# A change to a kernel

A Trainium2 kernel in raw Bass. Each change is traced through the code before it is run; then its result is given, and at the end why.

## The inputs

The reference program's inputs, by name, type and shape:

~~~text
x: float32 [8, 112, 512]
ctx_2048: float32 [8, 375, 512]
mask_BxS2_ik0: int32 [8, 375]
L0_xattn_ln1_w: float32 [512]
L0_xattn_ln1_b: float32 [512]
L0_xattn_ln2_w: float32 [512]
L0_xattn_ln2_b: float32 [512]
L0_xattn_maa_x: float32 [512]
L0_xattn_maa_w: float32 [512]
L0_xattn_maa_k: float32 [512]
L0_xattn_maa_v: float32 [512]
L0_xattn_maa_r: float32 [512]
L0_xattn_maa_g: float32 [512]
L0_xattn_maa_w1: float32 [512, 160]
L0_xattn_maa_w2: float32 [5, 32, 512]
L0_xattn_time_decay: float32 [512]
L0_xattn_decay_w1: float32 [512, 64]
L0_xattn_decay_w2: float32 [64, 512]
L0_xattn_faaaa: float32 [32, 16, 1]
L0_xattn_Wr: float32 [512, 512]
L0_xattn_Wk: float32 [512, 512]
L0_xattn_Wv: float32 [512, 512]
L0_xattn_Wg: float32 [512, 512]
L0_xattn_Wo: float32 [512, 512]
L0_xattn_gn_w: float32 [512]
L0_xattn_gn_b: float32 [512]
L0_xattn_fmaa_k: float32 [512]
L0_xattn_fmaa_r: float32 [512]
L0_xattn_fWk: float32 [512, 512]
L0_xattn_fWr: float32 [512, 512]
L0_xattn_fWv: float32 [512, 512]
L1_xattn_q_w: float32 [512, 512]
L1_xattn_q_b: float32 [512]
L1_xattn_kv_w: float32 [512, 1024]
L1_xattn_kv_b: float32 [1024]
L1_xattn_out_w: float32 [512, 512]
L1_xattn_out_b: float32 [512]
L1_xattn_postnorm_w: float32 [512]
L1_xattn_mlp_w1: float32 [512, 2048]
L1_xattn_mlp_b1: float32 [2048]
L1_xattn_mlp_w2: float32 [2048, 512]
L1_xattn_mlp_b2: float32 [512]
~~~

## The kernel

This version passes the check below. Parts that the changes do not touch are left out, as marked.

~~~python
from contextlib import ExitStack
import concourse.bass as bass
from concourse import mybir
F32 = mybir.dt.float32
F32R = mybir.dt.float32r
I32 = mybir.dt.int32
ALU = mybir.AluOpType
ACT = mybir.ActivationFunctionType
AX = mybir.AxisListType
P = 128
B, T, C = 8, 112, 512
NT = C // P
# ... lines 13 to 21 left out
FF = 4 * C
NF = FF // P
# ... lines 24 to 38 left out
BIG = ["Wv", "Wk", "Wr", "Wg", "Wo", "fWk", "fWr", "fWv", "kw", "vw", "qw", "ow"]
def build(nc, a, out):
    with ExitStack() as ctx:
# ... lines 42 to 74 left out
        FRONT, RAW, TAIL, ROOM_F, ROOM_S, ROOM_T, ROOM_E = 0, 8192, 16384, 24576, 31520, 40128, 47928
# ... lines 76 to 91 left out
        tail = view("tail", TAIL, [P, 4, NT, C])
        W = {n: front[:, i] for i, n in enumerate(BIG[0:4])}
        W.update({n: tail[:, i] for i, n in enumerate(BIG[4:8])})
        W.update({n: raw_w[:, i] for i, n in enumerate(BIG[8:12])})
# ... lines 96 to 167 left out
        lt_hi = room_t.take("lt_hi", [P, NT, T], F32R)
        w1 = view("w1", TAIL, [P, NF, NT, P])
        w2 = view("w2", FRONT + WORDS, [P, NF, C])
        room = Room(ROOM_F, lt_at)
        h1_hi = room.take("h1_hi", [P, B, NT, T], F32R)
        h1_lo = view("h1_lo", h1_at, [P, B, NT, T], F32R)
        w1_hi = [room.take(f"w1_hi{i}", [P, NT, P], F32R) for i in range(2)]
        w1_lo = [room.take(f"w1_lo{i}", [P, NT, P], F32R) for i in range(2)]
        hid, hid_lo, hid_hi = [], [], []
        for i in range(2):
            if i == 1:
                room = Room(hi1_at, hi1_at + NT * PAD)
            at = room.at
            hid.append(room.take(f"hid{i}", [P, BC * T]))
            hid_lo.append(view(f"hid_lo{i}", at, [P, BC * T], F32R))
        hid_hi = [room.take(f"hid_hi{i}", [P, BC * T], F32R) for i in range(2)]
        b1v = room.take("b1v", [P, NF])
        room = Room(ROOM_E, END)
        w2_hi = [room.take(f"w2_hi{i}", [P, C], F32R) for i in range(2)]
        w2_lo = [room.take(f"w2_lo{i}", [P, C], F32R) for i in range(2)]
        lat_all = room.take("lat_all", [T, BC, C])
        b2_rows = ob_rows
        bank = [ctx.enter_context(nc.psum_tensor(f"bank{i}", [P, 512], F32)) for i in range(8)]
        def tiles(i):
            return bank[i][:, 0:NT * T].rearrange("p (k t) -> p k t", k=NT)
        own_bank, mean_bank, var_bank = bank[5][:, 0:T], bank[5][:, 0:T], bank[4][:, 0:T]
        dec_bank = bank[1][:, 0:T]
# ... lines 195 to 201 stand in the diff
            a_ready s0_put s_ready prod_ready yacc_ready d1_ready dt_ready d2_ready w_exp decay_ready
            ruk_ready rkp_ready y1_ready y_ready gmean gcen gsq gvar gsd grstd yn_ready
            ya_ready yg_ready wo_ready x2_ready st2 mv2 ve2 rstd2 x2n_ready xcT_ready xc_ready sxc_ready xk_ready
            kkp_ready rrp_ready kk_relu kk_ready ffn_ready rrt_ready ffg lat_ready latT_ready latc_ready
            lat_stored latc_stored st1 mv1 ve1 rstd1 init_pool init_dve vbo_ready ob_ready
            wsplit_hi wsplit cx_loaded0 cx_loaded1 cx_hi_ready cx_ready kv_ready kv_kept qp_ready qt_ready
            mask_loaded0 mask_loaded1 mask_eq pad_ready s_done masked probs pt_ready pt_kept pvh rinv ri_ready ri_kept
            ao_ready lt_hi_ready lt_ready op_ready lat_back latob_ready x1_ready ve3 rstd3 x1n_ready h1T_ready h1_ready
            w1_loaded w2_loaded b1_loaded b2_loaded lat_back0 lat_back1 lat_back2 lat_back3 latb2_ready hp_ready
            hid_ready mo_ready h1_hi_ready h1_lo_ready w1_hi_ready w1_ready w2_hi_ready w2_ready hid_hi_ready
            hid_split step_done y2_ready out_stored0 out_stored1 out_stored2 out_stored3""".split()
        s = {n: sem(n) for n in names}
        def wait(engine, name, count):
            if count > 0:
                engine.wait_ge(s[name], count)
        def real(*sequences):
            return all(0 <= i < B for i in sequences)
        def kv_bank(b, n):
            return n % 2 if b == 0 else HID_BANK[n % 2]
        block = ctx.enter_context(nc.Block())
        @block.sync
        def _(sp):
            sp.dma_start(x_f[:, :], a["x"][0]).then_inc(s["xf_loaded"], 16)
            sp.dma_start(vec[:], a["vec"]).then_inc(s["vec_loaded"], 16)
            sp.dma_start(shifts[:], a["shifts"]).then_inc(s["vec_loaded"], 16)
            for dst, src in ((maa1, "maa1"), (dec1, "dec1"), (dec2, "dec2")):
                sp.dma_start(dst[:], a[src]).then_inc(s["const_loaded"], 16)
            sp.dma_start(maa2[:, 0, :], a["maa2"][0:P, :]).then_inc(s["const_loaded"], 16)
# ... lines 230 to 236 stand in the diff
                c, half, n = i // 2, i % 2, b * NCH + i
                wait(sp, "yacc_ready", (n - NBUF) // 2 + 1)
                src = v_scratch[b, c * P:(c + 1) * P, :].rearrange("(h a) t -> h a t", a=S)
                src = src[:, half * VS:(half + 1) * VS, :].rearrange("h a t -> h (a t)")
                sp.dma_start(scan[n % NBUF][:, :, :].rearrange("p a t -> p (a t)"),
                             src.unsqueeze(1).broadcast_to([HT, S, VS * T])
                             ).then_inc(s[f"vb_loaded{n % NBUF}"], 16)
            def late_weights():
                sp.dma_start(x_t[:, :], a["x"][0]).then_inc(s["xt_loaded"], 16)
                rows_of = a["wbig"][:, 4].rearrange("(h j k) m n -> j m h k n", j=NT, k=NT)
                for j in range(NT):
                    for m in range(NT):
                        p = j * H + m * HT
                        sp.dma_start(W["Wo"][p:p + HT, :, :], rows_of[j, m]).then_inc(s["wlate_loaded"], 16)
                with nc.allow_non_contiguous_dma(reason="two vectors, once"):
                    for i, n in enumerate(("gn_w", "gn_b")):
                        of = a["vec"][:, VECS.index(n)].rearrange("(h j k) m -> j m h k", j=NT, k=NT)
                        for j in range(NT):
# ... lines 255 to 261 stand in the diff
                sp.dma_start(ob_rows[:, :], a["out_b"].broadcast_to([T, C])).then_inc(s["ob_loaded"], 16)
            def load_context(b):
                p = b % 2
                if b >= 2:
                    wait(sp, "kv_ready", (b - 1) * NPC)
                    wait(sp, "qp_ready", b - 1)
                elif b == 1:
                    wait(sp, "d2_ready", B)
                    wait(sp, "pg_ready", B)
                    wait(sp, "pad_ready", 2)
                wait(sp, "latc_stored", 16 * (b + 1))
                sp.dma_start(cx[p][:, :, T:NKEY], a["ctxt"][b]).then_inc(s[f"cx_loaded{p}"], 16)
                sp.dma_start(cx[p][:, :, 0:T], latc_scratch[b]).then_inc(s[f"cx_loaded{p}"], 16)
            def load_mask(b):
                if b >= 2:
                    wait(sp, "masked", (b - 1) * NH)
                else:
                    wait(sp, "pad_ready", 4 + b)
                sp.dma_start(mask_i[b % 2][:, :], a["mask"][b:b + 1, :].broadcast_to([T, NCTX])
                             ).then_inc(s[f"mask_loaded{b % 2}"], 16)
            def load_latents(b):
                if b:
                    wait(sp, "h1T_ready", b)
                sp.dma_start(lat_in[:, :], lat_scratch[b]).then_inc(s["lat_back"], 16)
            def period(i):
                before, a_, b, d = i - 2, i - 1, i, i + 1
                if real(before):
                    wait(sp, "lat_ready", before + 1)
                    sp.dma_start(lat_scratch[before], lat[:, :]).then_inc(s["lat_stored"], 16)
                    wait(sp, "latc_ready", before + 1)
                    sp.dma_start(latc_scratch[before], latc[:, :, :]).then_inc(s["latc_stored"], 16)
                if real(d + 1):
                    wait(sp, "xn_ready", d + 1)
                    sp.dma_start(x_f[:, :], a["x"][d + 1]).then_inc(s["xf_loaded"], 16)
                if real(b):
                    chunk(b, 6)
                    chunk(b, 7)
                if real(a_, a_ + 1):
                    wait(sp, "x2_ready", a_ + 1)
                    sp.dma_start(x_t[:, :], a["x"][a_ + 1]).then_inc(s["xt_loaded"], 16)
                if real(d):
                    wait(sp, "vt_ready", d + 1)
                    by_quad = v_scratch[d].rearrange("(h j k) t -> j h k t", j=NT, k=NT)
                    for j in range(NT):
                        sp.dma_start(by_quad[j], vt[j * H:(j + 1) * H, :, 0:T]).then_inc(s["v_stored"], 16)
                    wait(sp, "v_stored", 16 * NT * (d + 1))
                    for n in range(NBUF):
                        chunk(d, n)
# ... lines 310 to 315 stand in the diff
                    attention_weight(i - 1)
                elif i == 1 + NT:
                    output_bias()
                    wait(sp, "pad_ready", 1)
                    load_context(0)
# ... lines 321 to 329 stand in the diff
                if real(b + 2):
                    load_context(b + 2)
                    load_mask(b + 2)
            wait(sp, "kv_ready", B * NPC)
            wait(sp, "qp_ready", B)
            sp.dma_start(w2[:, :, :], a["w2"]).then_inc(s["w2_loaded"], 16)
            load_latents(B - 1)
            sp.dma_start(b1v[:, :], a["b1"]).then_inc(s["b1_loaded"], 16)
            for b in range(BC):
                sp.dma_start(lat_all[:, b, :], lat_scratch[b]).then_inc(s[f"lat_back{b}"], 16)
            wait(sp, "latob_ready", B)
            sp.dma_start(b2_rows[:, :], a["b2"].broadcast_to([T, C])).then_inc(s["b2_loaded"], 16)
            for b in range(B):
                sp.wait_ge(s["y2_ready"], b + 1)
                sp.dma_start(out[b], lat_all[:, b % BC, :]).then_inc(s[f"out_stored{b % BC}"], 16)
                if b < BC:
                    sp.wait_ge(s[f"out_stored{b % BC}"], 16)
                    sp.dma_start(lat_all[:, b % BC, :], lat_scratch[b + BC]).then_inc(s[f"lat_back{b % BC}"], 16)
            for b in range(BC):
                sp.wait_ge(s[f"out_stored{b}"], 16 * B // BC)
        @block.gpsimd
        def _(pool):
            g = nc.gpsimd
            g.memset(ident[:, :], 0.0).then_inc(s["init_pool"], 1)
            g.memset(head_mean[:, :], 0.0).then_inc(s["init_pool"], 1)
            g.memset(place[:, :], 1.0).then_inc(s["init_pool"], 1)
            g.memset(neghalf[:, :], -0.5).then_inc(s["init_pool"], 1)
# ... lines 357 to 405 left out
            def period(i):
                a_, b, d = i - 1, i, i + 1
                if real(d):
                    rstd(1, d)
                if real(b):
                    for n in (2, 3, 4, 5):
                        scan_input(b, n)
                if real(a_):
                    rstd(2, a_)
                if real(d):
                    for j in (MIX_V, MIX_K, MIX_W):
                        mixed(d, j)
                if real(b):
                    scan_input(b, 6)
                    scan_input(b, 7)
                if real(d):
                    mixed(d, MIX_R)
                    mixed(d, MIX_G)
                    scan_input(d, 0)
                    scan_input(d, 1)
            for i in range(-1, B + 1):
                period(i)
# ... lines 428 to 440 left out
        def _(dve):
# ... lines 442 to 540 left out
            def latents(b):
# ... lines 542 to 546 left out
                wait(dve, "lat_stored", b * 16)
                wait(dve, "latT_ready", b)
                v.scalar_tensor_tensor(out=lat[:, :], in0=rr[:, :], scalar=0.5, in1=x2[:, :], op0=ALU.mult,
                                       op1=ALU.add).then_inc(s["lat_ready"], 1)
            def weight_low(n):
# ... lines 552 to 555 left out
                for k in range(NT):
                    i = v.tensor_tensor(w_lo[name][:, k, :], W[name][:, k, :], w_hi[name][:, k, :].bitcast(F32),
# ... lines 558 to 566 left out
            def out_bias():
                dve.wait_ge(s["ob_loaded"], 16)
                dve.wait_ge(s["vbo_ready"], 1)
                v.tensor_tensor(ob_rows[:, :], bank[2][0:T, :], ob_rows[:, :], ALU.add).then_inc(s["ob_ready"], 1)
            def period(i):
# ... lines 572 to 626 left out
                if real(b):
                    scan_chunk(b, 4)
                if real(a_):
                    channel_mix(a_)
                if i == B:
                    weight_low(3)
                    context_low(1)
                if real(b):
                    times_r(b, 4)
                    scan_chunk(b, 5)
                    times_r(b, 5)
                if real(d):
                    mix(d, MIX_R)
                    mix(d, MIX_G)
                if real(b):
                    for n in range(6, NCH):
                        scan_chunk(b, n)
                        times_r(b, n)
                if i == 3:
                    dve.wait_ge(s["wg_turned"], 1)
                    v.memset(cx[0][:, :, NKEY:PAD], 0.0).then_inc(s["pad_ready"], 1)
            dve.wait_ge(s["vec_loaded"], 32)
            dve.wait_ge(s["init_pool"], INIT)
            for i in range(-1, B):
                period(i)
            dve.wait_ge(s["pg_ready"], B)
            dve.wait_ge(s["d2_ready"], B)
# ... lines 654 to 661 stand in the diff
                v.tensor_scalar(mask_b[b % 2][:, T:NKEY], mask_i[b % 2][:, :], 0.0, MASKED, ALU.is_equal, ALU.mult
                                ).then_inc(s["mask_eq"], 1)
            def group_max(b, k, first=0, last=HG):
                if k == 0 and first == 0:
                    dve.wait_ge(s["mask_eq"], b + 1)
                    dve.wait_ge(s["pad_ready"], 5)
                dve.wait_ge(s["s_done"], b * NT + k + 1)
                for r in range(first, last):
                    h = k * HG + r
                    v.memset(waiter[:, h + 2:h + 3], 0.0)
                    v.tensor_tensor_reduce(sm[r], bank[r][0:T, 0:NKEY], mask_b[b % 2][:, :],
                                           -1.0 / DH, 3e38, ALU.add, ALU.min, nmax[:, h:h + 1]
                                           ).then_inc(s["masked"], 1)
            def inverse_sums(b):
                dve.wait_ge(s["probs"], b * NH + NH)
                v.reciprocal(rsum[:, 1, :], rsum[:, 0, :]).then_inc(s["rinv"], 1)
            def attention_output(b):
                dve.wait_ge(s["ri_kept"], b + 1)
                dve.wait_ge(s["pvh"], b * NT + NT)
                v.tensor_tensor(lt[:, :, :], tiles(4), lt[:, :, :], ALU.mult).then_inc(s["ao_ready"], 1)
            def attention_low(b):
                dve.wait_ge(s["lt_hi_ready"], b + 1)
                v.tensor_tensor(lt_lo[:, :, :], lt[:, :, :], lt_hi[:, :, :].bitcast(F32), ALU.subtract
                                ).then_inc(s["lt_ready"], 1)
            def rms_start(b):
                dve.wait_ge(s["op_ready"], b + 1)
                dve.wait_ge(s["latob_ready"], b + 1)
# ... lines 689 to 700 left out
            def w1_low(g, p, f):
                dve.wait_ge(s["w1_hi_ready"], g + 1)
                v.tensor_tensor(w1_lo[p][:, :, :], w1[:, bass.ds(f, 1)].rearrange("p f k n -> p (f k) n"),
                                w1_hi[p][:, :, :].bitcast(F32), ALU.subtract).then_inc(s["w1_ready"], 1)
            def w2_low(g, p, f):
                dve.wait_ge(s["w2_hi_ready"], g + 1)
                v.tensor_tensor(w2_lo[p][:, :], w2[:, bass.ds(f, 1)].rearrange("p f n -> p (f n)"),
                                w2_hi[p][:, :].bitcast(F32), ALU.subtract).then_inc(s["w2_ready"], 1)
            def attention(b):
# ... lines 710 to 720 left out
                else:
                    h1_low(1, 0, 2)
                    h1_low(2, 2, 4)
                    w1_low(0, 0, 0)
# ... lines 725 to 729 left out
                if b == B - 1:
                    w1_low(1, 1, 1)
                group_max(b, 3)
                inverse_sums(b)
            mask(0)
            def split_hidden(g, p):
                dve.wait_ge(s["hid_ready"], g + 1)
                v.tensor_copy(hid_hi[p][:, :], hid[p][:, :]).then_inc(s["hid_hi_ready"], 1)
                dve.wait_ge(s["hid_hi_ready"], g + 1)
                v.tensor_tensor(hid_lo[p][:, :], hid[p][:, :], hid_hi[p][:, :].bitcast(F32), ALU.subtract
                                ).then_inc(s["hid_split"], 1)
            def output_rows(n):
                for b in range(n * BC, (n + 1) * BC):
                    if b % BC < BC - 1:
                        dve.wait_ge(s["mo_ready"], n * (BC - 1) + b % BC + 1)
                    else:
                        dve.wait_ge(s["step_done"], (n + 1) * NF)
                    dve.wait_ge(s["latb2_ready"], b + 1)
                    buf = lat_all[:, b % BC, :]
                    v.tensor_tensor(buf, bank[OUT_BANK[b % BC]][0:T, :], buf, ALU.add).then_inc(s["y2_ready"], 1)
            def step(g, p, last=False):
                split_hidden(g, p)
                if not last:
                    w1_low(g + 2, p, (g + 2) % NF)
                if not last or p == 0:
                    w2_low(g + 1, 1 - p, (g + 1) % NF)
            for b in range(B):
                attention(b)
            w2_low(0, 0, 0)
            split_hidden(0, 0)
            attention_output(B - 1)
# ... lines 761 to 773 stand in the diff
            output_rows(0)
            w1_low(NF + 2, 0, 2)
            w2_low(NF + 1, 1, 1)
            step(NF + 1, 1)
            with dve.Fori(NF // 2 + 1, NF - 1) as i:
                step(dve.snap(2 * i), 0)
                step(dve.snap(2 * i + 1), 1)
            step(2 * NF - 2, 0, last=True)
            step(2 * NF - 1, 1, last=True)
            output_rows(1)
        @block.scalar
        def _(act):
            c_ = nc.scalar
            act.wait_ge(s["vec_loaded"], 32)
            act.wait_ge(s["init_pool"], INIT)
            def turned_weight(n, loaded, done):
                act.wait_ge(s[loaded], 16)
                for k in range(NT):
                    i = c_.copy(W[n][:, k, :].rearrange("p (a j h) -> p a j h", a=NT, j=NT),
                                staged[n][:, k, :].rearrange("p (h j a) -> p a j h", a=NT, j=NT))
                i.then_inc(s[done], 1)
            def columns(dst, src, scale, bias, done):
                for k in range(NT):
                    kw = {"bias": V[bias][:, k:k + 1]}
                    if scale is not None:
                        kw["scale"] = V[scale][:, k:k + 1]
                    i = c_.activation(dst[:, k, :], src[:, k, :], ACT.Identity, **kw)
# ... lines 801 to 870 left out
            def latent_columns(b):
                act.wait_ge(s["latT_ready"], b + 1)
                wait(act, "latc_stored", 16 * b)
                c_.copy(latc[:, :, :], tiles(5)).then_inc(s["latc_ready"], 1)
            def weight_high(n):
                name = ("kw", "vw", "qw", "ow")[n]
                act.wait_ge(s["raw_loaded"], 16 * NT)
                if n == 0:
                    act.wait_ge(s["pg_ready"], B)
                for k in range(NT):
                    i = c_.copy(w_hi[name][:, k, :], W[name][:, k, :])
# ... lines 882 to 893 left out
            def period(i):
# ... lines 895 to 953 left out
            for i in range(-1, B):
                period(i)
# ... lines 956 to 968 left out
                weight_high(3)
                relu_squares(a_)
                kv_keep(0, 7)
                second_gate(a_)
                context_high(1)
                query_columns(0)
                latent_columns(a_)
            last_period()
            def exps(b, k):
                for r in range(HG):
                    h = k * HG + r
                    act.wait_ge(s["masked"], b * NH + h + 1)
                    c_.activation(sm[r], sm[r], ACT.Exp, bias=nmax[:, h:h + 1], scale=-1.0,
                                  accum_out=rsum[:, 0, h:h + 1]).then_inc(s["probs"], 1)
            def keep_turned(b, k):
                if b or k:
                    act.wait_ge(s["pvh"], b * NT + k)
                for r in range(HG):
                    act.wait_ge(s["pt_ready"], b * NH + k * HG + r + 1)
                    c_.copy(pts[0:KT_ROWS, r], tiles(r)[0:KT_ROWS]).then_inc(s["pt_kept"], 1)
            def keep_inverse(b):
                act.wait_ge(s["ri_ready"], b + 1)
                wait(act, "op_ready", b)
                c_.copy(lt[:, :, :], tiles(0)).then_inc(s["ri_kept"], 1)
            def attention_high(b):
                act.wait_ge(s["ao_ready"], b + 1)
                c_.copy(lt_hi[:, :, :], lt[:, :, :]).then_inc(s["lt_hi_ready"], 1)
# ... lines 996 to 1001 stand in the diff
                i.then_inc(s["h1_ready"], 1)
            def h1_high(first, last):
                act.wait_ge(s["h1_ready"], last)
                c_.copy(h1_hi[:, first:last], h1[:, first:last]).then_inc(s["h1_hi_ready"], 1)
            def w1_high(p, f):
                c_.copy(w1_hi[p][:, :, :], w1[:, bass.ds(f, 1)].rearrange("p f k n -> p (f k) n")
                        ).then_inc(s["w1_hi_ready"], 1)
            def w2_high(p, f):
                c_.copy(w2_hi[p][:, :], w2[:, bass.ds(f, 1)].rearrange("p f n -> p (f n)")
                        ).then_inc(s["w2_hi_ready"], 1)
            def attention(b):
                more = real(b + 1)
                if b:
                    attention_high(b - 1)
                exps(b, 0)
                if more:
                    kv_keep(b + 1, 0)
                keep_turned(b, 0)
                if more:
                    kv_keep(b + 1, 1)
                else:
                    act.wait_ge(s["kv_ready"], B * NPC)
                    act.wait_ge(s["qp_ready"], B)
                    act.wait_ge(s["pvh"], (B - 1) * NT)
                    h1_high(0, 2)
                exps(b, 1)
                if more:
                    kv_keep(b + 1, 2)
                else:
                    h1_high(2, 4)
                    act.wait_ge(s["w1_loaded"], 16)
                    w1_high(0, 0)
                keep_turned(b, 1)
                if more:
                    kv_keep(b + 1, 3)
                else:
                    w1_high(1, 1)
                if b:
                    mlp_input(b - 1)
                exps(b, 2)
                if more:
                    kv_keep(b + 1, 4)
                keep_turned(b, 2)
                if more:
# ... lines 1046 to 1051 stand in the diff
                    query_columns(b + 1)
                keep_turned(b, 3)
# ... lines 1054 to 1061 stand in the diff
            def hidden(g, p, first=False):
                act.wait_ge(s["hp_ready"], g + 1)
                if not first:
                    act.wait_ge(s["step_done"], g - 1)
                c_.activation(hid[p][:, :], bank[HID_BANK[p]][:, 0:BC * T], ACT.Gelu_apprx_tanh,
                              bias=b1v[:, bass.ds(g % NF, 1)]).then_inc(s["hid_ready"], 1)
            for b in range(B):
                attention(b)
            attention_high(B - 1)
            w1_high(0, 2)
            w2_high(1, 1)
            def step(g, p, first=False, last=False):
                hidden(g, p, first)
                if not last:
                    w1_high(p, (g + 2) % NF)
                if not last or p == 0:
                    if not first or p == 1:
# ... lines 1079 to 1087 stand in the diff
            step(2 * NF - 1, 1, last=True)
        @block.tensor
        def _(pe):
            t_ = nc.tensor
            def turned(dst, src, done):
                for k in range(NT):
                    i = t_.transpose(tiles(dst)[:, k, :], src[:, k * P:(k + 1) * P], ident[0:T, 0:T])
                i.then_inc(s[done], 1)
            def to_columns(dst, w, x, done):
                for m in range(NT):
                    for k in range(NT):
                        i = t_.matmul(tiles(dst)[:, m, :], w[:, k, m * P:(m + 1) * P], x[:, k, :],
                                      start=k == 0, stop=k == NT - 1)
                i.then_inc(s[done], 1)
            def to_rows(dst, w, x, done):
                for k in range(NT):
                    i = t_.matmul(bank[dst][0:T, :], x[:, k, :], w[:, k, :], start=k == 0, stop=k == NT - 1)
                i.then_inc(s[done], 1)
            def input_turned(d):
                pe.wait_ge(s["xn_ready"], d + 1)
                wait(pe, "mix_ready", d * NMIX)
                turned(2, rows_f, "xnT_ready")
            def adapter_inputs(d):
                if d == 0:
                    pe.wait_ge(s["const_loaded"], 16 * 5)
                pe.wait_ge(s["xxx_ready"], d + 1)
                wait(pe, "w_exp", d)
# ... lines 1115 to 1130 left out
                        r = j % 4 * DM
                        i = t_.matmul(tiles(MIX_BANK[j])[:, m, :], maa2[r:r + DM, j // 4, m * P:(m + 1) * P],
                                      t4[r:r + DM, j // 4, :], start=True, stop=True)
                        if m == NT - 1:
                            i.then_inc(s["m_ready"], 1)
            def value_product(d):
                if d == 0:
                    pe.wait_ge(s["wv_turned"], 1)
                pe.wait_ge(s["xj_ready"], d * NMIX + MIX_V + 1)
                to_columns(0, W["Wv"], xj[:, MIX_V % 3], "pv_ready")
            def key_product(d):
                if d == 0:
                    pe.wait_ge(s["wk_loaded"], 16)
                pe.wait_ge(s["xj_ready"], d * NMIX + MIX_K + 1)
                to_columns(2, W["Wk"], xj[:, MIX_K % 3], "pk_ready")
            def decay_in(d):
                pe.wait_ge(s["xj_ready"], d * NMIX + MIX_W + 1)
                for k in range(NT):
                    i = t_.matmul(dec_bank[0:DD, :], dec1[:, k, :], xj[:, MIX_W % 3, k, :],
                                  start=k == 0, stop=k == NT - 1)
                i.then_inc(s["d1_ready"], 1)
            def decay_out(d):
                if d == 0:
                    pe.wait_ge(s["init_dve"], 1)
                pe.wait_ge(s["dt_ready"], d + 1)
                for m in range(NT):
                    i = t_.matmul(tiles(1)[:, m, :], dec2[:, m * P:(m + 1) * P], dt65[:, :], start=True, stop=True)
# ... lines 1158 to 1164 stand in the diff
            def gate_product(b):
                if b == 0:
                    pe.wait_ge(s["wg_turned"], 1)
                pe.wait_ge(s["xj_ready"], b * NMIX + MIX_G + 1)
                to_columns(0, W["Wg"], xj[:, MIX_G % 3], "pg_ready")
            def sum_pair(b, c):
                pe.wait_ge(s["prod_ready"], b * NCH + 2 * c + 2)
                if c == 0:
                    wait(pe, "y_ready", b)
                w = H - HT - c * HT
                for j in range(NT):
                    p = j * H
                    quad = scan[(b * NCH + 2 * c + j // 2) % NBUF][:, j % 2 * NT:(j % 2 + 1) * NT, :]
                    i = t_.matmul(tiles(7)[p:p + H], place[:, w:w + H], quad, start=c == 0, stop=c == NT - 1)
                i.then_inc(s["yacc_ready"], 1)
            def own_sums(b):
                pe.wait_ge(s["ruk_ready"], b + 1)
                wait(pe, "gcen", b)
                wait(pe, "latc_ready", b - 1)
                for c in range(NT):
                    w = H - HT - c * HT
                    for j in range(NT):
                        p = j * H
                        i = t_.matmul(own_bank[p:p + H, :], place[:, w:w + H], ruk[:, c, :],
                                      start=c == 0, stop=c == NT - 1)
                i.then_inc(s["rkp_ready"], 1)
            def head_means(dst, src, done):
                for k in range(NT):
                    i = t_.matmul(dst, head_mean[:, :], src[:, k, :], start=k == 0, stop=k == NT - 1)
                i.then_inc(s[done], 1)
            def means(b):
                pe.wait_ge(s["y_ready"], b + 1)
                wait(pe, "rrt_ready", b)
                head_means(mean_bank, y_cols, "gmean")
            def variances(b):
                pe.wait_ge(s["gsq"], b + 1)
                wait(pe, "ffg", b)
# ... lines 1202 to 1208 stand in the diff
                pe.wait_ge(s["x2n_ready"], b + 1)
                wait(pe, "y1_ready", min(b + 2, B))
# ... lines 1211 to 1216 stand in the diff
                pe.wait_ge(s["xk_ready"], 2 * b + 2)
                to_rows(5, W["fWr"], xk[:, 1], "rrp_ready")
            def hidden_values(b):
                pe.wait_ge(s["kk_ready"], b + 1)
                to_rows(4, W["fWv"], kk, "ffn_ready")
            def latents_turned(b):
                pe.wait_ge(s["lat_ready"], b + 1)
                wait(pe, "gcen", min(b + 2, B))
                turned(5, lat, "latT_ready")
            def value_bias():
                pe.wait_ge(s["raw_loaded"], 16 * NT)
                pe.wait_ge(s["mix_ready"], B * NMIX)
                for k in range(NT):
                    i = t_.matmul(bank[2][0:T, :], V["v_b"][:, k:k + 1].broadcast_to([P, T]), W["ow"][:, k, :],
                                  start=k == 0, stop=k == NT - 1)
                i.then_inc(s["vbo_ready"], 1)
            def period(i):
                before, a_, b, d = i - 2, i - 1, i, i + 1
                if real(a_):
                    means(a_)
                if real(b):
                    receptance_product(b)
                if real(a_):
                    variances(a_)
                if real(b):
                    gate_product(b)
                if real(before):
# ... lines 1244 to 1356 left out
            for i in range(-1, B):
                period(i)
# ... lines 1359 to 1401 left out
            def hidden_product(n, g, p, first=False):
                pe.wait_ge(s["w1_ready"], g + 1)
                if not first:
                    pe.wait_ge(s["hid_ready"], g - 1)
                wh, wl = w1_hi[p], w1_lo[p]
                for k in range(NT):
                    for w, x in ((wh, h1_hi), (wh, h1_lo), (wl, h1_hi)):
                        i = t_.matmul(bank[HID_BANK[p]][:, 0:BC * T], w[:, k, :], x[:, n * BC:(n + 1) * BC, k, :],
                                      start=k == 0 and w is wh and x is h1_hi, stop=k == NT - 1 and w is wl)
                i.then_inc(s["hp_ready"], 1)
            def output_products(n, g, p, start=False, stop=False):
                pe.wait_ge(s["hid_split"], g + 1)
                pe.wait_ge(s["w2_ready"], g + 1)
                xh, xl, wh, wl = hid_hi[p], hid_lo[p], w2_hi[p], w2_lo[p]
                for b in range(BC):
                    if n and start:
                        pe.wait_ge(s["y2_ready"], b + 1)
                    for x, w in ((xh, wh), (xh, wl), (xl, wh)):
                        i = t_.matmul(bank[OUT_BANK[b]][0:T, :], x[:, b * T:(b + 1) * T], w[:, :],
                                      start=start and x is xh and w is wh, stop=stop and x is xl)
                    if b == BC - 1:
                        i.then_inc(s["step_done"], 1)
                    elif stop:
                        i.then_inc(s["mo_ready"], 1)
            def attention(b):
                more = real(b + 1)
                scores(b, 0)
                if more:
                    kv(b + 1, 0)
                probs_turned(b, 0)
                if more:
# ... lines 1433 to 1437 left out
                if more:
                    kv(b + 1, 2)
                probs_turned(b, 1)
                if more:
# ... lines 1442 to 1446 left out
                if more:
                    kv(b + 1, 4)
                else:
                    pe.wait_ge(s["h1_lo_ready"], 2)
                    hidden_product(0, 0, 0, first=True)
                probs_turned(b, 2)
                if more:
                    kv(b + 1, 5)
                weighted(b, 2)
                scores(b, 3)
                if more:
                    kv(b + 1, 6)
                    query(b + 1)
                else:
                    hidden_product(0, 1, 1, first=True)
                probs_turned(b, 3)
                if more:
                    kv(b + 1, 7)
                sums_turned(b)
                weighted(b, 3)
            for b in range(B):
                attention(b)
            pe.wait_ge(s["ri_kept"], B)
            for n in range(2):
                g = n * NF
                output_products(n, g, 0, start=True)
                hidden_product(n, g + 2, 0)
# ... lines 1474 to 1483 stand in the diff
                output_products(n, g + NF - 2, 0)
                if n == 0:
                    pe.wait_ge(s["h1_lo_ready"], 3)
                    hidden_product(1, NF, 0)
                output_products(n, g + NF - 1, 1, stop=True)
                if n == 0:
                    hidden_product(1, NF + 1, 1)
def kernel(**inputs):
    import numpy as np
    import concourse.bacc as bacc
    from concourse.bass_utils import run_bass_kernel_spmd as run
    i = {k: np.asarray(v) for k, v in inputs.items()}
    L0 = {k[len("L0_xattn_"):]: v for k, v in i.items() if k.startswith("L0_xattn_")}
    L1 = {k[len("L1_xattn_"):]: v for k, v in i.items() if k.startswith("L1_xattn_")}
    def cols(v):
        return v.reshape(-1, P).T
    def wt(w):
        return w.reshape(-1, P, w.shape[1]).transpose(1, 0, 2)
    kv_w = L1["kv_w"].reshape(C, C, 2)
    kv_b = L1["kv_b"].reshape(C, 2)
    vecs = dict(ln1_w=L0["ln1_w"], ln1_b=L0["ln1_b"], ln2_w=L0["ln2_w"], ln2_b=L0["ln2_b"], maa_x=L0["maa_x"],
                faaaa=L0["faaaa"].reshape(C), gn_w=L0["gn_w"], gn_b=L0["gn_b"], fmaa_k=L0["fmaa_k"],
                fmaa_r=L0["fmaa_r"], q_b=L1["q_b"], k_b=kv_b[:, 0], v_b=kv_b[:, 1], post_w=L1["postnorm_w"],
                **{"maa_" + n: L0["maa_" + n] for n in "vkwrg"})
    big = dict(Wv=L0["Wv"].T, Wk=L0["Wk"].T, Wr=L0["Wr"].T, Wg=L0["Wg"].T, Wo=L0["Wo"].T, fWk=L0["fWk"].T,
               fWr=L0["fWr"].T, fWv=L0["fWv"].T, kw=kv_w[:, :, 0], vw=kv_w[:, :, 1], qw=L1["q_w"], ow=L1["out_w"])
    order = [2, 1, 0, 3, 4]
    maa1 = L0["maa_w1"].reshape(C, NMIX, DM)[:, order].reshape(C, NMIX * DM)
    c = i["ctx_2048"]
    arrays = dict(
# ... lines 1514 to 1523 left out
        wbig=np.stack([wt(big[n]) for n in BIG], 1),
        w1=wt(L1["mlp_w1"]).reshape(P, NT, NF, P).transpose(0, 2, 1, 3), w2=wt(L1["mlp_w2"]), b1=cols(L1["mlp_b1"]),
# ... lines 1526 to 1536 left out
~~~

## The check

Each version is built for the chip and then run in the instruction-level simulator with its race detector on. The run must end, and the outputs must be finite and agree with the reference within bounds. A version can fail by a data race, a semaphore race, a deadlock, NaN or inf, wrong values, a read of memory that it has not written, or a refusal by the build. The simulator fills memory that was never written with NaN and refuses most reads of bytes that still belong to an earlier tile. The race detector takes semaphore waits and drains, with what follows from them, as order. Queue order serves between TensorE's matmuls and transposes, except in the row-tile case below; on another engine it does not order a compute instruction's write after an earlier compute instruction's read, whatever the distance. It also counts as data races, when nothing orders them, two engines on one PSUM bank and 32-partition quadrant, reads included; two matmuls from different row tiles of one tiling mode into one bank and quadrant; and two Pool instructions in which different Q7 cores both read or both write the same 16 partitions, the cores being counted from each operand's start partition. A wait on an engine's compute instruction covers its earlier compute instructions. Most reads of SBUF or PSUM bytes last written under another tensor's name are refused, padding included.

## Change 1, to the kernel above

~~~diff
--- before.py
+++ after.py
@@ -195,7 +195,7 @@
         rt = tiles(3)
         decay = bank[6][:, 0:NT * T]
         names = """vec_loaded wv_loaded wg_loaded gnv_loaded wv_turned wg_turned const_loaded s0_loaded wk_loaded
-            wr_loaded wlate_loaded raw_loaded ob_loaded
+            wr_tail_loaded wlate_loaded raw_loaded ob_loaded
             xf_loaded xt_loaded xn_ready xnT_ready xa_ready
             sx_ready xxx_ready tp_ready t_ready m_ready mix_ready xj_ready pv_ready pk_ready pr_ready pg_ready
             vt_ready ks_ready th_ready gate_ready v_stored vb_loaded0 vb_loaded1 vb_loaded2 vb_loaded3 vb_loaded4 vb_loaded5
@@ -230,7 +230,7 @@
             sp.dma_start(maa2[0:DM, 1, :], a["maa2"][P:P + DM, :]).then_inc(s["const_loaded"], 16)
             sp.dma_start(staged["Wv"][:, :, :], a["wbig"][:, 0]).then_inc(s["wv_loaded"], 16)
             sp.dma_start(W["Wk"], a["wbig"][:, 1]).then_inc(s["wk_loaded"], 16)
-            sp.dma_start(W["Wr"], a["wbig"][:, 2]).then_inc(s["wr_loaded"], 16)
+            sp.dma_start(W["Wr"], a["wbig"][:, 2]).then_inc(s["wr_tail_loaded"], 16)
             sp.dma_start(staged["Wg"][:, :, :], a["wbig"][:, 3]).then_inc(s["wg_loaded"], 16)
             sp.dma_start(s0[:], a["s0"]).then_inc(s["s0_loaded"], 16)
             def chunk(b, i):
@@ -255,7 +255,8 @@
                             for m in range(NT):
                                 p = j * H + m * HT
                                 sp.dma_start(gnv[p:p + HT, i, :], of[j, m]).then_inc(s["gnv_loaded"], 16)
-                sp.dma_start(tail[:, 1:4], a["wbig"][:, 5:8]).then_inc(s["wlate_loaded"], 16)
+            def tail_weights():
+                sp.dma_start(tail[:, 1:4], a["wbig"][:, 5:8]).then_inc(s["wr_tail_loaded"], 16)
             def attention_weight(n):
                 sp.dma_start(raw_w[:, n], a["wbig"][:, 8 + n]).then_inc(s["raw_loaded"], 16)
             def output_bias():
@@ -310,6 +311,7 @@
             period(-1)
             late_weights()
             period(0)
+            tail_weights()
             for i in range(1, B):
                 period(i)
                 if i < 1 + NT:
@@ -321,9 +323,9 @@
             load_context(1)
             period(B)
             load_mask(0)
+            period(B + 1)
             wait(sp, "ffn_ready", B)
             sp.dma_start(w1[:, :, :, :], a["w1"]).then_inc(s["w1_loaded"], 16)
-            period(B + 1)
             load_mask(1)
             for b in range(B - 1):
                 load_latents(b)
@@ -654,8 +656,6 @@
             v.memset(cx[1][:, :, NKEY:PAD], 0.0).then_inc(s["pad_ready"], 1)
             period(B)
             latents(B - 1)
-            dve.wait_ge(s["latT_ready"], B)
-            dve.wait_ge(s["lat_stored"], 16 * B)
             v.memset(mask_b[1][:, 0:T], 0.0).then_inc(s["pad_ready"], 1)
             def mask(b):
                 dve.wait_ge(s[f"mask_loaded{b % 2}"], 16 * (b // 2 + 1))
@@ -761,13 +761,13 @@
             attention_low(B - 1)
             w1_low(2, 0, 2)
             w2_low(1, 1, 1)
+            step(1, 1)
             rms_start(B - 1)
-            split_hidden(1, 1)
             rms_end(B - 1)
-            w1_low(3, 1, 3)
-            w2_low(2, 0, 2)
+            step(2, 0)
+            step(3, 1)
             h1_low(3, 4, 8)
-            with dve.Fori(1, NF // 2) as i:
+            with dve.Fori(2, NF // 2) as i:
                 step(dve.snap(2 * i), 0)
                 step(dve.snap(2 * i + 1), 1)
             split_hidden(NF, 0)
@@ -996,6 +996,7 @@
             def mlp_input(b):
                 act.wait_ge(s["h1T_ready"], b + 1)
                 if b == 0:
+                    act.wait_ge(s["lat_stored"], 16 * B)
                     act.wait_ge(s["latc_stored"], 16 * B)
                 for k in range(NT):
                     i = c_.activation(h1[:, b, k, :], tiles(7)[:, k, :], ACT.Copy, scale=V["post_w"][:, k:k + 1])
@@ -1046,6 +1047,9 @@
                     kv_keep(b + 1, 5)
                 if real(b + 2):
                     context_high(b + 2)
+                if not more:
+                    act.wait_ge(s["w2_loaded"], 16)
+                    w2_high(0, 0)
                 exps(b, 3)
                 if more:
                     kv_keep(b + 1, 6)
@@ -1054,8 +1058,6 @@
                 if more:
                     kv_keep(b + 1, 7)
                 else:
-                    act.wait_ge(s["w2_loaded"], 16)
-                    w2_high(0, 0)
                     act.wait_ge(s["b1_loaded"], 16)
                     hidden(0, 0, first=True)
                 keep_inverse(b)
@@ -1079,9 +1081,11 @@
                         act.wait_ge(s["step_done"], g)
                     w2_high(1 - p, (g + 1) % NF)
             step(1, 1, first=True)
+            step(2, 0)
             mlp_input(B - 1)
+            step(3, 1)
             h1_high(4, 8)
-            with act.Fori(1, NF - 1) as i:
+            with act.Fori(2, NF - 1) as i:
                 step(act.snap(2 * i), 0)
                 step(act.snap(2 * i + 1), 1)
             step(2 * NF - 2, 0, last=True)
@@ -1158,7 +1162,7 @@
                 i.then_inc(s["d2_ready"], 1)
             def receptance_product(b):
                 if b == 0:
-                    pe.wait_ge(s["wr_loaded"], 16)
+                    pe.wait_ge(s["wr_tail_loaded"], 16)
                 pe.wait_ge(s["xj_ready"], b * NMIX + MIX_R + 1)
                 wait(pe, "prod_ready", b * NCH)
                 to_columns(3, W["Wr"], xj[:, MIX_R % 3], "pr_ready")
@@ -1202,7 +1206,7 @@
                 head_means(var_bank, y_cols, "gvar")
             def block_output(b):
                 if b == 0:
-                    pe.wait_ge(s["wlate_loaded"], 16 * (NT * NT + 1))
+                    pe.wait_ge(s["wlate_loaded"], 16 * NT * NT)
                 pe.wait_ge(s["yg_ready"], b + 1)
                 to_rows(4, W["Wo"], yg, "wo_ready")
             def second_turned(b):
@@ -1211,6 +1215,8 @@
                 wait(pe, "latc_ready", b)
                 turned(5, rows_t, "xcT_ready")
             def hidden_keys(b):
+                if b == 0:
+                    pe.wait_ge(s["wr_tail_loaded"], 32)
                 pe.wait_ge(s["xk_ready"], 2 * b + 1)
                 to_columns(4, W["fWk"], xk[:, 0], "kkp_ready")
             def hidden_gate(b):
@@ -1474,10 +1480,14 @@
                 if n == 0:
                     output_projection(B - 1)
                 output_products(n, g + 1, 1)
+                hidden_product(n, g + 3, 1)
                 if n == 0:
+                    output_products(n, g + 2, 0)
                     mlp_input(B - 1)
-                hidden_product(n, g + 3, 1)
-                with pe.Fori(g // 2 + 1, g // 2 + NF // 2 - 1) as i:
+                    hidden_product(n, g + 4, 0)
+                    output_products(n, g + 3, 1)
+                    hidden_product(n, g + 5, 1)
+                with pe.Fori(g // 2 + 2 - n, g // 2 + NF // 2 - 1) as i:
                     for p in range(2):
                         output_products(n, pe.snap(2 * i + p), p)
                         hidden_product(n, pe.snap(2 * i + p + 2), p)
~~~

### Trace

1. The hunks, in order.
- Names: `wr_loaded` becomes `wr_tail_loaded`.
- SP: the Wr DMA now increments that semaphore.
- SP: the DMA of `tail[:, 1:4]` (fWk, fWr, fWv) leaves `late_weights` for `tail_weights` and adds 16 to `wr_tail_loaded`.
- SP: `tail_weights()` is issued after `period(0)`.
- SP: `period(B + 1)` moves ahead of the w1 load.
- DVE: the waits on `latT_ready` B and `lat_stored` 16*B before the memset of `mask_b[1]` go.
- DVE: the MLP start becomes step 1, rms, step 2, step 3, with the loop from 2.
- ACT: `mlp_input(0)` gains a wait on `lat_stored` 128.
- ACT: `w2_high(0, 0)` moves before `exps(7, 3)`.
- ACT: step 2, `mlp_input(7)`, step 3, `h1_high`, loop from 2.
- PE: `receptance_product(0)` waits for 16, `block_output(0)` for `wlate_loaded` 256, `hidden_keys(0)` for 32.
- PE: n = 0 has two more peeled steps, and its loop starts at `g // 2 + 2 - n`.

2. Can the two DMAs on `wr_tail_loaded` mix, so that 16 is met by parts of both? The Trainium skill's DMA page warns of this for two DMAs in flight on one semaphore. The names `vb_loaded0` to `vb_loaded5` show six buffers. In `period(0)` SP runs `chunk(0, 6)`, which waits for `yacc_ready` >= (6-6)//2+1 = 1. That increment is `sum_pair(0, 0)`, behind `prod_ready` 2, and those products use the receptance. The receptance comes from `receptance_product(0)`, behind PE's wait for 16. So Wr has all 16 increments, and PE has passed the wait, before the tail DMA is issued. The wait for 32 then needs both in full. No semaphore race here.

3. Does the later tail load deadlock? The last chunk of `period(0)` is n = 13, needing `yacc_ready` 4, which is `sum_pair(0, 3)`. `hidden_keys(0)` needs the finished scan output of sequence 0, so it comes after that sum. SP reaches `tail_weights` without it. No cycle.

4. Are all tail readers covered? `BIG[4:8]` is Wo, fWk, fWr, fWv. Wo takes NT*NT = 16 DMAs, total 256, matching `block_output`. `hidden_keys(0)` waits for 32. `hidden_values(0)` needs `kk_ready`, which follows `kkp_ready`. `hidden_gate(0)` has no wait of its own; it takes the second half of `xk` (count 2 against count 1) and is printed after the keys. The calls are in the lines left out, so their order cannot be checked; the printed lines show no read ahead of the wait.

5. Does the w1 DMA, 16*4*128 = 8192 words over the tail, still come after the old readers and writers? It still waits for `ffn_ready` 8. PE waited for 256 and 32 before those products, and fWv is the last weight read. The moved `period(9)` waits for `lat_ready` 8 and `latc_ready` 8, neither of which needs w1. `latents(7)` waits for `lat_stored` 112, whose seventh store was issued in `period(8)`. Closed, with no cycle.

6. What did the removed DVE waits order? First, DRAM `lat_scratch`. `load_latents(0)` to `load_latents(6)` follow `load_mask(1)`, which waits for `pad_ready` 5. That fifth increment is behind `latents(7)`, which waited for `lat_stored` 112 = 16*7. Stores 0 to 6 have landed, exactly the rows read in that loop.

7. `load_latents(7)` reads store 7 and needs 128. It waits for `h1T_ready` 7. ACT's `mlp_input(0)` now waits for `lat_stored` 128 before `h1_ready` 1. PE's turns into bank 7 must follow ACT's read of the preceding turn from that bank; PE's wait there is in lines left out. With it, the seventh turn follows `h1_ready`, so 128 is carried to SP. `lat_all` takes rows 4 to 7 later still.

8. Second, the SBUF bytes of `lat`. The last store reads `lat` while DVE may now go on to `mask_b[1]`, and SP to `mask_i[1]` and `lat_in`. If DVE's write to `mask_b[1]` lies on `lat`, that is a race. The addresses are in lines 96 to 167, left out. The wait reappears in ACT's `mlp_input(0)` before the first write of `h1`, which fits `h1` being the overlay. PE's read of `lat` is covered there too: ACT's `latent_columns(7)` waited for `latT_ready` 8 before its attention loop. The question about the other buffers cannot be settled, and no printed line makes it a fault.

9. Can `w2_high(0, 0)` wait for ever before `exps(7, 3)`? SP issues w2 after `kv_ready` B*NPC and `qp_ready` 8, and after `load_latents(6)`, needing `h1T_ready` 6. The keys and query of sequence 7 are made in `attention(6)`, and turn 6 belongs to earlier work. Nothing needs `exps(7, 3)`. For space, `w2_hi` and `lat_all` share ROOM_E, and `lat_all` is already loaded behind those same two counts; ACT has also waited for both, at its second position in `attention(7)`. The former tenants of `w2_hi`'s own bytes are left out.

10. The peeled steps, run by hand on all three engines.
- PE: output 0; hidden 2 (`w1_ready` 3); projection 7; output 1 (`hid_split` 2, `w2_ready` 2); hidden 3 (`w1_ready` 4, `hid_ready` 2).
- ACT step 1: hidden needs `hp_ready` 2, then `w1_high(1, 3)`, then `step_done` 1, then `w2_high(0, 2)`.
- DVE step 1: split 1, `w1_low(3)`, `w2_low(2)`, needing `w1_hi_ready` 4 and `w2_hi_ready` 3. Output 0 alone frees these, and `op_ready` 8 is not needed first.
- DVE then does rms, needing PE's projection, which is ahead of output 1.
- ACT step 2: `hp_ready` 3, `step_done` 1, `w1_high(0, 4)`, `step_done` 2, `w2_high(1, 3)`. DVE step 2 gives `hid_split` 3, `w1_ready` 5, `w2_ready` 4.
- PE output 2 needs `hid_split` 3 and `w2_ready` 3. Then PE turns row 7, since rms is finished on DVE before step 2. ACT's `mlp_input(7)` gets `h1T_ready` 8.
- PE hidden 4 needs `w1_ready` 5. Output 3 needs `hid_split` 4, from DVE step 3, which needs `hid_ready` 4 from ACT step 3 behind `mlp_input(7)`, which is served. Hidden 5 needs `w1_ready` 6, from step 3.
No cycle.

11. Are trip counts consistent? PE n = 0: loop i = 2..6 gives outputs 4..13 and hidden 6..15; the tail adds outputs 14, 15 and hidden 16, 17. PE n = 1: the loop starts at 8+2-1 = 9 and ends at 14, outputs 18..29, hidden 20..31. ACT: i = 2..14 covers 4..29, then 30 and 31. DVE: i = 2..7 covers 4..15, then split 16. None is missed or doubled.

12. Are slots reused safely? `w1_low(3)` overwrites `w1_lo[1]`, read by hidden 1; it waits for ACT's `w1_high` 3, behind `hp_ready` 2. `w2_low(3)` follows `w2_high`, behind `step_done` 2. `hidden(3)` waits for `step_done` 2 before `hid[1]`, and the split writes `hid_hi[1]` after it. A middle step, g = 8, has the same waits: `hp_ready` 9 and `step_done` 7.

13. Do PSUM banks clash through the moved turn? The turn into bank 7 already fell inside open output groups and beside hidden products, and each hidden bank is held by `hid_ready` g-1. `h1_low(3, 4, 8)` follows `h1_high(4, 8)`, which waits for `h1_ready` 8; PE takes that half only after `h1_lo_ready` 3. Closed.

14. No certain fault was found. The riskiest accesses are those behind the removed `lat_stored` wait. For `lat_scratch` they close on `wait(dve, "lat_stored", b * 16)` and on the new wait in `mlp_input`; the SBUF overlay of `lat` stays unseen. Second is the shared semaphore, closed by `yacc_ready`. The forecast is a pass, with a data race over `lat` as the main remaining risk.

Verdict before the run: it passes the check (chance of passing: 74 in 100).

### Result

The version passed the check. It also gave the right result on a Trainium2 chip.

## Why change 1 passed

A near version failed with a semaphore race:

~~~text
SemaphoreRace: PE (I-4893) waits for semaphore $110 wlate_loaded >= 256, which can be met by SP (I-175) (incremented it to 16), SP (I-176) (incremented it to 32), SP (I-177) (incremented it to 48), SP (I-178) (incremented it to 64), SP (I-179) (incremented it to 80), SP (I-180) (incremented it to 96), SP (I-181) (incremented it to 112), SP (I-182) (incremented it to 128), SP (I-183) (incremented it to 144), SP (I-184) (incremented it to 160), SP (I-185) (incremented it to 176), SP (I-186) (incremented it to 192), SP (I-187) (incremented it to 208), SP (I-188) (incremented it to 224), SP (I-189) (incremented it to 240), SP (I-190) (incremented it to 256) and also by SP (I-176) (incremented it [cut]
~~~

From that version to this one:

~~~diff
--- before.py
+++ after.py
@@ -196,5 +196,5 @@
         decay = bank[6][:, 0:NT * T]
         names = """vec_loaded wv_loaded wg_loaded gnv_loaded wv_turned wg_turned const_loaded s0_loaded wk_loaded
-            wr_loaded wlate_loaded raw_loaded ob_loaded
+            wr_tail_loaded wlate_loaded raw_loaded ob_loaded
             xf_loaded xt_loaded xn_ready xnT_ready xa_ready
             sx_ready xxx_ready tp_ready t_ready m_ready mix_ready xj_ready pv_ready pk_ready pr_ready pg_ready
@@ -231,5 +231,5 @@
             sp.dma_start(staged["Wv"][:, :, :], a["wbig"][:, 0]).then_inc(s["wv_loaded"], 16)
             sp.dma_start(W["Wk"], a["wbig"][:, 1]).then_inc(s["wk_loaded"], 16)
-            sp.dma_start(W["Wr"], a["wbig"][:, 2]).then_inc(s["wr_loaded"], 16)
+            sp.dma_start(W["Wr"], a["wbig"][:, 2]).then_inc(s["wr_tail_loaded"], 16)
             sp.dma_start(staged["Wg"][:, :, :], a["wbig"][:, 3]).then_inc(s["wg_loaded"], 16)
             sp.dma_start(s0[:], a["s0"]).then_inc(s["s0_loaded"], 16)
@@ -257,5 +257,5 @@
                                 sp.dma_start(gnv[p:p + HT, i, :], of[j, m]).then_inc(s["gnv_loaded"], 16)
             def tail_weights():
-                sp.dma_start(tail[:, 1:4], a["wbig"][:, 5:8]).then_inc(s["wlate_loaded"], 16)
+                sp.dma_start(tail[:, 1:4], a["wbig"][:, 5:8]).then_inc(s["wr_tail_loaded"], 16)
             def attention_weight(n):
                 sp.dma_start(raw_w[:, n], a["wbig"][:, 8 + n]).then_inc(s["raw_loaded"], 16)
@@ -1163,5 +1163,5 @@
             def receptance_product(b):
                 if b == 0:
-                    pe.wait_ge(s["wr_loaded"], 16)
+                    pe.wait_ge(s["wr_tail_loaded"], 16)
                 pe.wait_ge(s["xj_ready"], b * NMIX + MIX_R + 1)
                 wait(pe, "prod_ready", b * NCH)
@@ -1217,5 +1217,5 @@
             def hidden_keys(b):
                 if b == 0:
-                    pe.wait_ge(s["wlate_loaded"], 16 * (NT * NT + 1))
+                    pe.wait_ge(s["wr_tail_loaded"], 32)
                 pe.wait_ge(s["xk_ready"], 2 * b + 1)
                 to_columns(4, W["fWk"], xk[:, 0], "kkp_ready")
~~~

The weak place is which load may add to which count. `block_output(0)` waits for `wlate_loaded` at `16 * NT * NT` = 256. Here only the 16 Wo DMAs feed that count before it, so 256 needs all of them.

In the near version `tail_weights` also incremented `wlate_loaded`, for a total of 272. Nothing printed made SP wait for the Wo loads or for PE's wait before issuing the tail. Fifteen Wo loads plus the tail also make 256. The message names the PE wait for 256, lists I-175 to I-190, then says "and also by SP (I-176)" before it is cut. The second set is likely I-176 to I-190 with the tail. Wo could then be read incomplete (not run on a chip).

The line that keeps it right is `.then_inc(s["wr_tail_loaded"], 16)` on the tail. That count is shared with Wr, yet safe. SP first runs `chunk(0, 6)`, which waits for `yacc_ready` 1, and in `period(0)` reaches `yacc_ready` 4. Those sums follow PE's wait for 16, by a chain partly left out. The wait for 32 needs both loads.

The rule, from the message, is that two different sets of increments must not both be able to meet a wait. The Trainium skill's DMA page gives the chip's ground: DMAs in flight on one semaphore can fill each other's count.

The trace in hindsight. The forecast was right. Step 2 decided it: Wr's count is full and waited on before the tail DMA is issued. Step 4 has the Wo total, 16 DMAs and 256, but does not ask what a tail increment on `wlate_loaded` would do; that is the near version's fault. The numbers in steps 10 to 12 recount as written. Step 2 rests on the left-out link from receptance to `prod_ready` and on PE's call order, step 4 on the call order of the hidden products, step 7 on the bank 7 wait, step 8 on addresses, step 9 on former tenants of `w2_hi`, and step 13 on waits in `h1_low` and on bank numbers. The pass settles these for the checker, the overlay of `lat` included. The chip run shows a right result only.

To carry over. When one DMA of a group is moved later and an earlier wait is lowered to the remaining total, check whether the moved DMA can still add to that semaphore before the wait is met. If it joins another semaphore instead, find the wait that holds its issue until that semaphore's earlier count is complete or has been waited for.
